# A change to a kernel

A Trainium2 kernel in raw Bass. Each change is traced through the code before it is run; then its result is given, and at the end why.

## The inputs

From the reference program:

~~~python
kernel_name = 'mk_gnn_preln_d2_gnn_r32_e87aa8'
~~~

The reference program's inputs, by name, type and shape:

~~~text
x: float32 [3125, 96]
src: int32 [53125]
dst: int32 [53125]
edge_attr_32: float32 [53125, 32]
L0_gnn_W: float32 [96, 96]
L0_gnn_B: float32 [96, 96]
L1_gnn_We: float32 [32, 96]
L1_gnn_be: float32 [96]
L1_gnn_W1: float32 [96, 96]
L1_gnn_b1: float32 [96]
L1_gnn_W2: float32 [96, 96]
L1_gnn_b2: float32 [96]
L1_gnn_gamma: float32 [96]
L1_gnn_beta: float32 [96]
~~~

## The kernel

This version passes the check below. Parts that the changes do not touch are left out, as marked.

~~~python
import concourse.bass as bass
from concourse import mybir
from contextlib import ExitStack
N_NODES = 3125
FEAT = 96
EDGE_FEAT = 32
N_EDGES = 53125
TILE = 128
TILES_PER_GROUP = 8
GROUP = TILE * TILES_PER_GROUP
N_GROUPS = -(-N_EDGES // GROUP)
N_TILES = N_GROUPS * TILES_PER_GROUP
# ... lines 13 to 15 left out
SLOTS = 4
ROUNDS = N_GROUPS // SLOTS
WINDOW = 80
N_WINDOWS = -(-N_NODES // WINDOW)
DENSE_K = SLOTS - 1
SRC_BUFFERS = 4
SRC_PITCH = N_NODES + N_NODES % 2
SRC_SHIFT = N_NODES // 2
assert GROUP <= 2048 and SRC_SHIFT < 2048 and N_NODES - SRC_SHIFT < 2048
PARTS = 125
PART_SPANS = ((0, 112), (112, PARTS))
BLOCKS = N_NODES // PARTS
ROW = FEAT + 1
BANK = 512
CHUNK_BLOCKS = BANK // ROW
N_CHUNKS = BLOCKS // CHUNK_BLOCKS
CHUNK_NODES = CHUNK_BLOCKS * PARTS
# ... lines 33 to 39 stand in the diff
def chunk_blocks(c):
    return slice(c * CHUNK_BLOCKS, (c + 1) * CHUNK_BLOCKS)
def gnn_two_layers(nc, x, src, dst, dst_grouped, edge_attr, w_neigh, w_self, w_edge, b_edge,
                   w1, b1, w2, b2, gamma, beta, out):
    fp32 = mybir.dt.float32
    i32 = mybir.dt.int32
# ... lines 46 to 54 left out
    with ExitStack() as ctx:
        def sb(name, shape, dt=fp32):
            return ctx.enter_context(nc.sbuf_tensor(name, shape, dt))
        def sem(name):
            return ctx.enter_context(nc.semaphore(name))
        x_sb = sb("x_sb", [PARTS, BLOCKS, FEAT])
        x_mid = sb("x_mid", [PARTS, BLOCKS, FEAT])
        h = sb("h", [PARTS, BLOCKS, FEAT])
        block_stats = sb("block_stats", [PARTS, BLOCKS, 6])
        mean_var = sb("mean_var", [PARTS, BLOCKS, 2])
        rstd = sb("rstd", [PARTS, BLOCKS])
        neg_mean_rstd = sb("neg_mean_rstd", [PARTS, BLOCKS])
# ... lines 67 to 73 stand in the diff
        dst_i = sb("dst_i", [TILE, N_TILES], i32)
        dst_f = sb("dst_f", [TILE, N_TILES])
        dst_rel = sb("dst_rel", [TILE, N_TILES])
        dst_pass = sb("dst_pass", [TILE, TILES_PER_GROUP])
        grp_i = sb("grp_i", [N_GROUPS, GROUP], i32)
        grp_min = sb("grp_min", [N_GROUPS, 1])
# ... lines 80 to 84 left out
        columns_i = sb("columns_i", [TILE, TILE], i32)
        columns_f = sb("columns_f", [TILE, TILE])
        windows_i = sb("windows_i", [TILE, N_WINDOWS], i32)
        windows_f = sb("windows_f", [TILE, N_WINDOWS])
        part_i = sb("part_i", [TILE, 1], i32)
        part_f = sb("part_f", [TILE, 1])
# ... lines 91 to 97 stand in the diff
        src_numbers = sb("src_numbers", [TILE, SRC_PITCH], fp16)
        src_onehot = sb("src_onehot", [TILE, SRC_BUFFERS, SRC_PITCH], fp16)
        dst_onehot = sb("dst_onehot", [TILE, TILES_PER_GROUP, WINDOW], fp16)
        src_numbers_i = src_onehot[:, 0:2, :].rearrange("p t n -> p (t n)").bitcast(i32)
        identity_h = sb("identity_h", [WINDOW, WINDOW], fp16)
        counts = sb("counts", [WINDOW, N_NODES], fp16)
        countsT = sb("countsT", [PARTS, BLOCKS, WINDOW], fp16)
        h_parts = [sb(f"h_part{i}", [PARTS, BLOCKS, ROW], bf16) for i in range(3)]
        gate_in = sb("gate_in", [1, 1], i32)
        gate_out = sb("gate_out", [1, 1], i32)
        w_neigh_sb = sb("w_neigh_sb", [ROW, ROW])
        w_self_sb = sb("w_self_sb", [FEAT, FEAT])
        w_edge_sb = sb("w_edge_sb", [EDGE_FEAT + 1, FEAT])
        w1_sb = sb("w1_sb", [FEAT, FEAT])
        w2_sb = sb("w2_sb", [FEAT, FEAT])
        vectors = sb("vectors", [FEAT, 4])
        bn_parts = sb("bn_parts", [FEAT, 2 * N_CHUNKS, 6])
        bn = sb("bn", [FEAT, 2])
        bn_scale = sb("bn_scale", [FEAT, 1])
# ... lines 117 to 123 stand in the diff
        edge_ps = [psum[:, 1 + half, 0:half_tiles * FEAT] for half in range(2)]
        def node_ps(c, width):
            return psum[0:PARTS, 3 + c, 0:CHUNK_BLOCKS * width].rearrange("p (b f) -> p b f", f=width)
        def half_columns(c, half):
            b0, b1_ = HALVES[half]
            return slice(c * CHUNK_NODES + b0 * PARTS, c * CHUNK_NODES + b1_ * PARTS)
        def half_ps(bank, half):
            b0, b1_ = HALVES[half]
            return psum[0:FEAT, bank, 0:(b1_ - b0) * PARTS]
        counts_ps = psum[0:WINDOW, 1:8, :].rearrange("d b n -> d (b n)")
        T_BLOCKS = 2 * BANK // WINDOW
        countsT_chunks = [(b, min(b + T_BLOCKS, BLOCKS)) for b in range(0, BLOCKS, T_BLOCKS)]
        def countsT_ps(n):
            b0, b1_ = countsT_chunks[n]
            bank = psum[0:PARTS, 1 + n, :].bitcast(fp16)
            return bank[:, 0:(b1_ - b0) * WINDOW].rearrange("s (b d) -> s b d", d=WINDOW)
        dense_ps = psum[0:ROW, 7, 2 * TILE:2 * TILE + WINDOW]
# ... lines 141 to 146 left out
        weights_loaded = sem("weights_loaded")
        edges_loaded = [sem(f"edges_loaded{k}") for k in range(SLOTS)]
        gathered = [[sem(f"gathered{layer}_{k}") for k in range(SLOTS)] for layer in range(2)]
        numbers_made = sem("numbers_made")
        borders_made = sem("borders_made")
        consts_made = sem("consts_made")
        dve_step = sem("dve_step")
        gate_passed = sem("gate_passed")
        slot_ready = sem("slot_ready")
# ... lines 156 to 158 left out
        h_dve = sem("h_dve")
        h_act = sem("h_act")
        table_written = [sem(f"table_written{layer}") for layer in range(2)]
        transposed = sem("transposed")
        hT_copied = sem("hT_copied")
# ... lines 164 to 168 left out
        onehot_ready = [sem(f"onehot_ready{layer}") for layer in range(2)]
        scattered = [sem(f"scattered{layer}") for layer in range(2)]
        src_numbered = sem("src_numbered")
        src_onehot_ready = sem("src_onehot_ready")
        src_onehot_free = sem("src_onehot_free")
        dst_onehot_ready = sem("dst_onehot_ready")
        counted = sem("counted")
        counts_copied = sem("counts_copied")
        countsT_done = sem("countsT_done")
        countsT_copied = sem("countsT_copied")
        dense_done = sem("dense_done")
        part_made = sem("part_made")
        rest_made = sem("rest_made")
        pass_shifted = sem("pass_shifted")
        pass_onehot = sem("pass_onehot")
        pass_scattered = sem("pass_scattered")
        sums_cleared = sem("sums_cleared")
        sums_done = sem("sums_done")
        neigh_done = sem("neigh_done")
        edge_terms = sem("edge_terms")
        summed = sem("summed")
        message_ready = sem("message_ready")
        hT_summed = sem("hT_summed")
        mm1_done = sem("mm1_done")
        r1_ready = sem("r1_ready")
        mm2_done = sem("mm2_done")
        h2_ready = sem("h2_ready")
        bn_var = sem("bn_var")
# ... lines 197 to 203 left out
        N_WEIGHTS = 10
        block = ctx.enter_context(nc.Block())
        @block.sync
        def _(sp):
            for c in range(N_CHUNKS):
                for p0, p1 in PART_SPANS:
                    sp.dma_start(x_sb[p0:p1, chunk_blocks(c)],
                                 node_major(x)[p0:p1, chunk_blocks(c)]).then_inc(x_loaded[c], 16)
            for layer in range(2):
                for c in range(N_CHUNKS):
                    sp.wait_ge(h_dve, layer * N_CHUNKS + c + 1)
                    sp.wait_ge(h_act, layer * N_CHUNKS + c + 1)
                    for p0, p1 in PART_SPANS:
# ... lines 217 to 223 stand in the diff
                for k in range(SLOTS):
                    sp.wait_ge(edge_terms, (r - 1) * SLOTS + k + 1)
                    sp.dma_start(edges[0:EDGE_FEAT, k, :],
                                 edge_attr[bass.ds(r * SLOTS + k, 1)].rearrange("g f e -> (g f) e")
                                 ).then_inc(edges_loaded[k], 16)
            for c in range(N_CHUNKS):
                sp.wait_ge(out_ready, c + 1)
                for p0, p1 in PART_SPANS:
                    sp.dma_start(node_major(out)[p0:p1, chunk_blocks(c)],
                                 x_mid[p0:p1, chunk_blocks(c)]).then_inc(out_written, 16)
            for written in (*table_written, out_written):
                sp.wait_ge(written, 32 * N_CHUNKS)
        @block.gpsimd
        def _(pool):
            nc.gpsimd.iota(columns_i[:], pattern=[[1, TILE]], base=0, channel_multiplier=0)
            nc.gpsimd.iota(windows_i[:], pattern=[[WINDOW, N_WINDOWS]], base=0, channel_multiplier=0)
            nc.gpsimd.iota(part_i[:], pattern=[[0, 1]], base=0, channel_multiplier=1)
            nc.gpsimd.drain().then_inc(numbers_made, 1)
# ... lines 242 to 250 stand in the diff
                    pool.wait_ge(slot_ready, layer * N_GROUPS + r * SLOTS + k + 2)
                    nc.gpsimd.tensor_tensor(gate_out[:], gate_in[:], gate_in[:],
                                            ALU.add).then_inc(gate_passed, 1)
                for j in range(TILES_PER_GROUP):
                    nc.gpsimd.indirect_dma_start(
                        out=rows[:, k, j, 0:FEAT], out_offset=None, in_=tables[layer],
                        in_offset=bass.IndirectOffsetOnAxis(ap=slot_idx[:, k, j:j + 1], axis=0),
                    ).then_inc(gathered[layer][k], 16)
            pool.wait_ge(table_written[0], 32 * N_CHUNKS)
            for k in range(DENSE_K):
# ... lines 261 to 277 left out
        def _(dve):
            steps = [0]
            def chained(instruction):
                steps[0] += 1
                instruction.then_inc(dve_step, 1)
                dve.wait_ge(dve_step, steps[0])
            def statistics(features, c):
                blocks = range(c * CHUNK_BLOCKS, (c + 1) * CHUNK_BLOCKS)
                for b in blocks:
                    last = nc.vector.bn_stats(block_stats[:, b], features[:, b])
                chained(last)
                for b in blocks:
                    last = nc.vector.bn_aggr(mean_var[:, b], block_stats[:, b])
                last.then_inc(var_ready, 1)
            def normalise(features, c, layer):
# ... lines 293 to 298 left out
                for b in own:
                    last = nc.vector.tensor_scalar(h[:, b], features[:, b], mean_var[:, b, 0:1], 0.0,
                                                   ALU.subtract, ALU.max)
                chained(last)
                for b in own:
                    last = nc.vector.tensor_scalar(h[:, b], h[:, b], rstd[:, b:b + 1], None, ALU.mult)
                last.then_inc(h_dve, 1)
            nc.vector.memset(eps_col[:], EPS).then_inc(consts_made, 1)
            for c in range(N_CHUNKS):
                dve.wait_ge(x_loaded[c], 32)
                statistics(x_sb, c)
                if c > 0:
                    normalise(x_sb, c - 1, 0)
            normalise(x_sb, N_CHUNKS - 1, 0)
# ... lines 313 to 333 stand in the diff
            nc.vector.tensor_reduce(grp_max[:], grp_i[:], AX, ALU.max)
            chained(nc.vector.memset(grp_odd[:], 0.0))
            for c in range(N_CHUNKS - 1):
                nc.vector.tensor_scalar(grp_odd[:, 1:2], part_f[0:N_GROUPS], float(CHUNK_ROUNDS[c][1] * SLOTS),
                                        float(CHUNK_NODES), ALU.is_ge, ALU.mult)
                chained(nc.vector.drain())
                chained(nc.vector.tensor_tensor(grp_odd[:, 0:1], grp_odd[:, 0:1], grp_odd[:, 1:2], ALU.add))
            chained(nc.vector.tensor_tensor(grp_odd[:, 2:3], grp_min[:], grp_odd[:, 0:1], ALU.is_lt))
            chained(nc.vector.tensor_tensor(grp_odd[:, 3:4], grp_max[:], grp_min[:], ALU.subtract))
            chained(nc.vector.tensor_scalar(grp_odd[:, 3:4], grp_odd[:, 3:4], float(WINDOW), None, ALU.is_ge))
            chained(nc.vector.tensor_tensor(grp_odd[:, 3:4], grp_odd[:, 3:4], grp_odd[:, 2:3], ALU.add))
# ... lines 345 to 347 left out
            chained(nc.vector.tensor_copy(dst_f[:], dst_i[:]))
            chained(nc.vector.memset(dst_f[:, LAST_TILE:], -1e6))
            chained(nc.vector.tensor_copy(dst_f[0:LAST_ROWS, LAST_TILE:], dst_i[0:LAST_ROWS, LAST_TILE:]))
            dve.wait_ge(starts_done, 1)
            nc.vector.tensor_tensor(
                dst_rel[:].rearrange("p (g t) -> p g t", t=TILES_PER_GROUP),
                dst_f[:].rearrange("p (g t) -> p g t", t=TILES_PER_GROUP),
                starts_ps.rearrange("p (g o) -> p g o", o=1).to_broadcast(
                    [TILE, N_GROUPS, TILES_PER_GROUP]), ALU.subtract)
# ... lines 357 to 371 stand in the diff
                for half in range(2):
                    tiles = slice(half * half_tiles, (half + 1) * half_tiles)
# ... lines 374 to 426 stand in the diff
                        nc.vector.tensor_tensor(
                            dst_pass[:], dst_f[:, group_tiles],
# ... lines 429 to 437 stand in the diff
                chained(nc.vector.drain())
                if layer == 0:
                    sums_ready_c = nc.vector.drain()
                    sums_ready_c.then_inc(sums_done, 1)
                    here = chunk_blocks(c)
                    dve.wait_ge(neigh_done, c + 1)
                    chained(nc.vector.tensor_scalar(degree[:, here], node_ps(c, ROW)[:, :, FEAT], 1.0, None, ALU.max))
                    chained(nc.vector.reciprocal(degree[:, here], degree[:, here]))
                    for b in range(CHUNK_BLOCKS):
                        node_b = c * CHUNK_BLOCKS + b
                        last = nc.vector.scalar_tensor_tensor(
                            x_mid[:, node_b], node_ps(c, ROW)[:, b, 0:FEAT], degree[:, node_b:node_b + 1],
                            x_mid[:, node_b], ALU.mult, ALU.add)
                    chained(last)
                    statistics(x_mid, c)
                    if c == 0:
                        dve.wait_ge(table_written[0], 32 * N_CHUNKS)
                        dve.wait_ge(transposed, 2 * N_CHUNKS)
                        if not general:
                            dve.wait_ge(part_made, 3)
                    normalise(x_mid, c, 1)
                else:
                    dve.wait_ge(hT_copied, 4 * N_CHUNKS)
                    here = slice(c * CHUNK_NODES, (c + 1) * CHUNK_NODES)
                    nc.vector.tensor_tensor(hT[:, here], hT[:, here], sums[1][0:FEAT, here],
                                            ALU.add).then_inc(hT_summed, 1)
                    for half in range(2):
                        dve.wait_ge(mm2_done, 2 * c + half + 1)
                        cols = h2T[:, half_columns(c, half)]
                        chained(nc.vector.tensor_scalar(cols, half_ps(5 + half, half), b2_col, None, ALU.add))
# ... lines 468 to 477 stand in the diff
                    for c in range(N_CHUNKS):
                        finish_chunk(layer, c, general)
                else:
# ... lines 481 to 491 stand in the diff
            for layer in range(2):
                before = steps[0]
                with dve.If(odd):
                    run_layer(layer, general=True)
                after = steps[0]
                steps[0] = before
                with dve.Else():
                    run_layer(layer, general=False)
                assert steps[0] == after
# ... lines 501 to 506 left out
            nc.vector.tensor_tensor(bn_shift[:], beta_col, bn_shift[:], ALU.subtract).then_inc(bn_ready, 1)
            for c in range(N_CHUNKS):
                dve.wait_ge(result_done, c + 1)
                nc.vector.tensor_tensor(x_mid[:, chunk_blocks(c)], x_mid[:, chunk_blocks(c)],
                                        node_ps(c, FEAT), ALU.add).then_inc(out_ready, 1)
        @block.scalar
        def _(act):
            act.dma_start(src_idx[:, 0:N_TILES], src).then_inc(src_loaded, 16)
            act.dma_start(src_idx[:, N_TILES:], src[:, 0:SLOTS * TILES_PER_GROUP]).then_inc(src_loaded, 16)
            act.dma_start(grp_i[:], dst_grouped).then_inc(grp_loaded, 16)
            act.dma_start(dst_i[:], dst).then_inc(dst_loaded, 16)
            def deviations(layer, c):
                act.wait_ge(var_ready, layer * N_CHUNKS + c + 1)
                nc.scalar.activation(rstd[:, chunk_blocks(c)], mean_var[:, chunk_blocks(c), 1], ACT.Sqrt,
                                     bias=eps_col[0:PARTS]).then_inc(std_ready, 1)
            def normalise(features, layer, c):
                act.wait_ge(std_inv, layer * N_CHUNKS + c + 1)
                for b in range(c * CHUNK_BLOCKS + DVE_BLOCKS, (c + 1) * CHUNK_BLOCKS):
                    last = nc.scalar.activation(h[:, b], features[:, b], ACT.Relu, bias=neg_mean_rstd[:, b:b + 1],
                                                scale=rstd[:, b:b + 1])
                last.then_inc(h_act, 1)
            def copy_transposed(layer):
                for n in range(2 * N_CHUNKS):
                    c, half = divmod(n, 2)
                    act.wait_ge(transposed, layer * 2 * N_CHUNKS + n + 1)
                    nc.scalar.copy(hT[:, half_columns(c, half)],
                                   half_ps(T_BANKS[n % 4], half)).then_inc(hT_copied, 1)
            act.wait_ge(consts_made, 1)
            for c in range(N_CHUNKS):
                deviations(0, c)
                normalise(x_sb, 0, c)
            for dst_ap, src_ap in ((w_self_sb[:], w_self), (w_edge_sb[0:EDGE_FEAT], w_edge),
                                   (w_edge_sb[EDGE_FEAT:], b_edge), (w1_sb[:], w1), (w2_sb[:], w2),
                                   (b1_col, b1), (b2_col, b2), (gamma_col, gamma), (beta_col, beta)):
# ... lines 541 to 553 stand in the diff
                act.wait_ge(countsT_done, r + 1)
                for n, (b0, b1_) in enumerate(countsT_chunks):
                    last = nc.scalar.copy(countsT[:, b0:b1_], countsT_ps(n))
                last.then_inc(countsT_copied, 1)
            def finish_features(c):
                deviations(1, c)
                normalise(x_mid, 1, c)
# ... lines 561 to 572 stand in the diff
            act.wait_ge(self_done, N_CHUNKS)
            copy_transposed(1)
            def relu_messages(group):
                for half in range(2):
                    tiles = slice(half * half_tiles, (half + 1) * half_tiles)
                    act.wait_ge(summed, 2 * group + half + 1)
                    nc.scalar.activation(message[:, tiles], message[:, tiles], ACT.Relu).then_inc(message_ready, 1)
# ... lines 580 to 584 left out
            act.wait_ge(weights_loaded, 16 * N_WEIGHTS)
# ... lines 586 to 604 left out
        def _(pe):
            def transpose_h(layer):
                for n in range(2 * N_CHUNKS):
                    c, half = divmod(n, 2)
                    b0, b1_ = HALVES[half]
                    pe.wait_ge(h_dve, layer * N_CHUNKS + c + 1)
                    pe.wait_ge(h_act, layer * N_CHUNKS + c + 1)
                    if n >= 4:
                        pe.wait_ge(hT_copied, layer * 2 * N_CHUNKS + n - 3)
                    for b in range(b0, b1_):
                        last = nc.tensor.transpose(
                            half_ps(T_BANKS[n % 4], half)[:, (b - b0) * PARTS:(b - b0 + 1) * PARTS],
# ... lines 617 to 639 stand in the diff
                group = r * SLOTS + k
                if layer == 0:
                    lhs, lhs_there = (lambda j: rows[:, k, j, :]), (gathered[0][k], (r + 1) * 16 * TILES_PER_GROUP)
                    halfway = None
                else:
                    pe.wait_ge(edges_loaded[k], (r + 1) * 16)
                    for j in range(TILES_PER_GROUP):
                        half, place = divmod(j, half_tiles)
                        last = nc.tensor.matmul(edge_ps[half][:, place * FEAT:(place + 1) * FEAT],
                                                edges[:, k, j * TILE:(j + 1) * TILE], w_edge_sb[:],
                                                start=True, stop=True)
                    last.then_inc(edge_terms, 1)
                    lhs, lhs_there = (lambda j: message[:, j, :]), (message_ready, 2 * group + 1)
                    halfway = (message_ready, 2 * group + 2)
                width = ROW if layer == 0 else FEAT
# ... lines 655 to 666 stand in the diff
                    for b in range(CHUNK_BLOCKS):
                        first = (c * CHUNK_BLOCKS + b) * PARTS
                        last = nc.tensor.matmul(node_ps(c, ROW)[:, b, :], sums[0][:, first:first + PARTS],
                                                w_neigh_sb[:], start=True, stop=True)
                    last.then_inc(neigh_done, 1)
                else:
                    pe.wait_ge(hT_summed, c + 1)
                    for half in range(2):
                        nc.tensor.matmul(half_ps(3 + half, half), w1_sb[:], hT[:, half_columns(c, half)],
                                         start=True, stop=True).then_inc(mm1_done, 1)
                    for half in range(2):
                        pe.wait_ge(r1_ready, 2 * c + half + 1)
                        if c > 0:
                            pe.wait_ge(h2_ready, 2 * c)
                        nc.tensor.matmul(half_ps(5 + half, half), w2_sb[:], r1T[:, half_columns(c, half)],
                                         start=True, stop=True).then_inc(mm2_done, 1)
            def count_edges(r):
                pe.wait_ge(dst_onehot_ready, r + 1)
                for j in range(TILES_PER_GROUP):
                    pe.wait_ge(src_onehot_ready, r * TILES_PER_GROUP + j + 1)
                    for first in range(0, N_NODES, BANK):
                        here = slice(first, min(first + BANK, N_NODES))
                        last = nc.tensor.matmul(counts_ps[:, here], dst_onehot[:, j, :],
                                                src_onehot[:, j % SRC_BUFFERS, here],
                                                start=(j == 0), stop=(j == TILES_PER_GROUP - 1))
                    last.then_inc(src_onehot_free, 1)
                nc.tensor.drain().then_inc(counted, 1)
            def transpose_counts(r):
                pe.wait_ge(counts_copied, r + 1)
                for n, (b0, b1_) in enumerate(countsT_chunks):
                    for b in range(b0, b1_):
                        last = nc.tensor.transpose(countsT_ps(n)[:, b - b0, :],
                                                   counts[:, b * PARTS:(b + 1) * PARTS], identity_h[:])
                last.then_inc(countsT_done, 1)
            def multiply_counts(r):
                pe.wait_ge(part_made, 3)
                pe.wait_ge(countsT_copied, r + 1)
                for b in range(BLOCKS):
                    for i, part in enumerate(h_parts):
                        last = nc.tensor.matmul(dense_ps, part[:, b, :], countsT[:, b, :],
                                                start=(b == 0 and i == 0), stop=(b == BLOCKS - 1 and i == 2))
                last.then_inc(dense_done, 1)
            def dense_round(r):
                count_edges(r)
                scatter_group(0, r, 0, general=False)
                transpose_counts(r)
                scatter_group(0, r, 1, general=False)
                multiply_counts(r)
# ... lines 715 to 726 stand in the diff
                    for c in range(N_CHUNKS):
# ... lines 728 to 733 stand in the diff
                            else:
                                for k in range(SLOTS):
                                    scatter_group(layer, r, k, general=False)
                        finish_chunk(layer, c)
            for c in range(N_CHUNKS):
                pe.wait_ge(resultT_ready, c + 1)
                for b in range(CHUNK_BLOCKS):
                    first = (c * CHUNK_BLOCKS + b) * PARTS
                    last = nc.tensor.transpose(node_ps(c, FEAT)[:, b, :], r1T[:, first:first + PARTS],
                                               identity[0:FEAT, 0:FEAT])
                last.then_inc(result_done, 1)
# ... lines 745 to 778 left out
~~~

## The check

Each version is built for the chip and then run in the instruction-level simulator with its race detector on. The run must end, and the outputs must be finite and agree with the reference within bounds. A version can fail by a data race, a semaphore race, a deadlock, NaN or inf, wrong values, a read of memory that it has not written, or a refusal by the build. The simulator fills memory that was never written with NaN and refuses most reads of bytes that still belong to an earlier tile.

## Change 1, to the kernel above

~~~diff
--- before.py
+++ after.py
@@ -33,7 +33,7 @@
 ROUNDS_PER_CHUNK = 3
 CHUNK_ROUNDS = [(c * ROUNDS_PER_CHUNK, min((c + 1) * ROUNDS_PER_CHUNK, ROUNDS)) for c in range(N_CHUNKS)]
 HALVES = [(0, (CHUNK_BLOCKS + 1) // 2), ((CHUNK_BLOCKS + 1) // 2, CHUNK_BLOCKS)]
-DVE_BLOCKS = 2
+DVE_BLOCKS = 1
 EPS = 1e-5
 assert N_GROUPS == SLOTS * ROUNDS and BLOCKS * PARTS == N_NODES and LAST_TILE == N_TILES - 1
 assert N_CHUNKS * CHUNK_BLOCKS == BLOCKS and CHUNK_ROUNDS[-1][1] == ROUNDS
@@ -67,7 +67,9 @@
         degree = sb("degree", [PARTS, BLOCKS])
         hT = sb("hT", [FEAT, N_NODES])
         r1T = sb("r1T", [FEAT, N_NODES])
-        h2T = sb("h2T", [FEAT, N_NODES])
+        h2T_space = sb("h2T_space", [TILE, N_NODES])
+        h2T = h2T_space[0:FEAT]
+        h_rest = h2T_space[0:PARTS, 0:BLOCKS * FEAT].rearrange("p (b f) -> p b f", f=FEAT)
         sums = [sb(f"sums{layer}", [ROW, N_NODES + WINDOW]) for layer in range(2)]
         src_idx = sb("src_idx", [TILE, N_TILES + SLOTS * TILES_PER_GROUP], i32)
         slot_idx = sb("slot_idx", [TILE, SLOTS, TILES_PER_GROUP], i32)
@@ -91,7 +93,7 @@
         identity = sb("identity", [TILE, TILE])
         ones = sb("ones", [N_GROUPS, TILE])
         rows = sb("rows", [TILE, SLOTS, TILES_PER_GROUP, ROW])
-        onehot = sb("onehot", [TILE, TILES_PER_GROUP, WINDOW])
+        onehot = [sb(f"onehot{i}", [TILE, TILES_PER_GROUP, WINDOW]) for i in range(2)]
         message = sb("message", [TILE, TILES_PER_GROUP, FEAT])
         edges = sb("edges", [EDGE_FEAT + 1, SLOTS, GROUP])
         src_f = sb("src_f", [TILE, N_TILES])
@@ -117,7 +119,7 @@
         bn_shift = sb("bn_shift", [FEAT, 1])
         eps_col = sb("eps_col", [TILE, 1])
         psum = ctx.enter_context(nc.psum_tensor("psum", [TILE, 8, BANK], fp32))
-        columns_ps = psum[:, 0, 2 * TILE:2 * TILE + WINDOW]
+        window_ps = [[psum[:, 0, 0:WINDOW], psum[:, bank, 2 * TILE:2 * TILE + WINDOW]] for bank in (6, 7)]
         starts_ps = psum[:, 0, TILE:TILE + N_GROUPS]
         odd_ps = psum[:, 0, TILE + N_GROUPS:TILE + N_GROUPS + 1]
         half_tiles = TILES_PER_GROUP // 2
@@ -217,7 +219,6 @@
                         sp.dma_start(node_major(tables[layer])[p0:p1, chunk_blocks(c)],
                                      h[p0:p1, chunk_blocks(c)]).then_inc(table_written[layer], 16)
                 if layer == 0:
-                    sp.wait_ge(consts_made, 1)
                     for k in range(SLOTS):
                         sp.dma_start(edges[0:EDGE_FEAT, k, :], edge_attr[k]).then_inc(edges_loaded[k], 16)
             with sp.Fori(1, ROUNDS) as r:
@@ -242,9 +243,13 @@
             nc.gpsimd.memset(gate_in[:], 0).then_inc(gate_passed, 1)
             nc.gpsimd.iota(src_numbers_i, pattern=[[1, SRC_PITCH]], base=-SRC_SHIFT, channel_multiplier=0)
             nc.gpsimd.drain().then_inc(numbers_made, 1)
-            nc.gpsimd.memset(sums[0][:], 0.0)
-            nc.gpsimd.memset(sums[1][:], 0.0)
-            nc.gpsimd.drain().then_inc(sums_cleared, 1)
+            pool.wait_ge(numbers_made, 2)
+            nc.gpsimd.tensor_copy(src_numbers[:], src_numbers_i).then_inc(src_numbered, 1)
+            pool.wait_ge(src_numbered, 1)
+            nc.gpsimd.memset(edges[EDGE_FEAT:, :, :], 1.0).then_inc(sums_cleared, 1)
+            for layer in range(2):
+                pool.wait_ge(sums_cleared, layer + 1)
+                nc.gpsimd.memset(sums[layer][:], 0.0).then_inc(sums_cleared, 1)
             def gather_group(layer, r, k):
                 if k % 2 == 0:
                     pool.wait_ge(gate_passed, (layer * N_GROUPS + r * SLOTS + k) // 2 + 1)
@@ -313,21 +318,28 @@
             dve.wait_ge(src_loaded, 32)
             nc.vector.tensor_copy(slot_idx[:].rearrange("p s t -> p (s t)"),
                                   src_idx[:, 0:SLOTS * TILES_PER_GROUP]).then_inc(slot_ready, SLOTS)
+            nc.vector.tensor_scalar(src_f[:], src_idx[:, 0:N_TILES], float(SRC_SHIFT), None, ALU.subtract)
+            chained(nc.vector.memset(ones[:], 1.0))
+            dve.wait_ge(src_numbered, 1)
+            def source_onehot(tile, n):
+                return nc.vector.tensor_scalar(src_onehot[:, n % SRC_BUFFERS], src_numbers[:], src_f[:, tile], None,
+                                               ALU.is_equal).then_inc(src_onehot_ready, 1)
+            for j in range(SRC_BUFFERS):
+                tile = DENSE_K * TILES_PER_GROUP + j
+                source_onehot(slice(tile, tile + 1), j)
             chained(nc.vector.memset(w_neigh_sb[:], 0.0))
-            nc.vector.memset(ones[:], 1.0).then_inc(src_onehot_free, SRC_BUFFERS)
+            nc.vector.drain().then_inc(src_onehot_free, SRC_BUFFERS)
             nc.vector.memset(w_neigh_sb[FEAT:ROW, FEAT:ROW], 1.0).then_inc(borders_made, 1)
             nc.vector.memset(rows[:, :, :, FEAT:ROW], 1.0)
             for i, part in enumerate(h_parts):
                 nc.vector.memset(part[:, :, FEAT:ROW], 1.0 if i == 0 else 0.0)
-            nc.vector.tensor_scalar(src_f[:], src_idx[:, 0:N_TILES], float(SRC_SHIFT), None, ALU.subtract)
             dve.wait_ge(numbers_made, 1)
             nc.vector.tensor_copy(windows_f[:], windows_i[:])
-            nc.vector.tensor_copy(columns_ps, columns_i[:, 0:WINDOW])
             nc.vector.tensor_copy(columns_f[:], columns_i[:])
             chained(nc.vector.tensor_copy(part_f[:], part_i[:]))
             nc.vector.tensor_scalar(identity[:], columns_f[:], part_f[:], None, ALU.is_equal)
-            chained(nc.vector.memset(edges[EDGE_FEAT:, :, :], 1.0))
-            nc.vector.tensor_copy(identity_h[:], identity[0:WINDOW, 0:WINDOW])
+            nc.vector.tensor_scalar(identity_h[:], columns_f[0:WINDOW, 0:WINDOW], part_f[0:WINDOW], None,
+                                    ALU.is_equal)
             nc.vector.drain().then_inc(consts_made, 1)
             dve.wait_ge(grp_loaded, 16)
             nc.vector.tensor_reduce(grp_min[:], grp_i[:], AX, ALU.min)
@@ -357,15 +369,18 @@
             nc.vector.tensor_copy(starts_i[:], starts_ps[0:1])
             chained(nc.vector.tensor_copy(odd_i[:], odd_ps[0:1]))
             nc.vector.drain().then_inc(routing_ready, 1)
-            for c in range(N_CHUNKS):
-                dve.wait_ge(self_done, c + 1)
-                nc.vector.tensor_tensor(x_mid[:, chunk_blocks(c)], x_sb[:, chunk_blocks(c)], node_ps(c, FEAT),
-                                        ALU.add).then_inc(self_added, 1)
-            def make_onehot(dst_of_edge, made=onehot):
+            def make_onehot(dst_of_edge, made):
                 shape = [TILE, TILES_PER_GROUP, WINDOW]
                 return nc.vector.tensor_tensor(
-                    made[:], columns_ps.rearrange("p (o n) -> p o n", o=1).to_broadcast(shape),
+                    made[:], columns_f[:, 0:WINDOW].rearrange("p (o n) -> p o n", o=1).to_broadcast(shape),
                     dst_of_edge.rearrange("p (t o) -> p t o", o=1).to_broadcast(shape), ALU.is_equal)
+            make_onehot(dst_rel[:, DENSE_K * TILES_PER_GROUP:SLOTS * TILES_PER_GROUP],
+                        dst_onehot).then_inc(dst_onehot_ready, 1)
+            def add_self_terms():
+                for c in range(N_CHUNKS):
+                    dve.wait_ge(self_done, c + 1)
+                    nc.vector.tensor_tensor(x_mid[:, chunk_blocks(c)], x_sb[:, chunk_blocks(c)], node_ps(c, FEAT),
+                                            ALU.add).then_inc(self_added, 1)
             def add_edge_terms(group, k, r):
                 dve.wait_ge(gathered[1][k], (r + 1) * 16 * TILES_PER_GROUP)
                 dve.wait_ge(edge_terms, group + 1)
@@ -374,53 +389,61 @@
                     nc.vector.tensor_tensor(
                         message[:, tiles], rows[:, k, tiles, 0:FEAT],
                         edge_ps[half].rearrange("p (t f) -> p t f", f=FEAT), ALU.add).then_inc(summed, 1)
-            def add_window(layer, start, made=psum[0:ROW, 0, 0:WINDOW]):
+            def add_window(layer, start, made):
                 window = sums[layer][:, bass.ds(start, WINDOW)]
-                return nc.vector.tensor_tensor(window, window, made, ALU.add)
-            def dense_onehots(r):
+                return nc.vector.tensor_tensor(window, window, made[0:ROW], ALU.add)
+            def dense_onehots(r, tiles):
                 group = r * SLOTS + DENSE_K
-                make_onehot(dst_rel[:, bass.ds(group * TILES_PER_GROUP, TILES_PER_GROUP)],
-                            dst_onehot).then_inc(dst_onehot_ready, 1)
-                for j in range(TILES_PER_GROUP):
+                if 0 in tiles:
+                    make_onehot(dst_rel[:, bass.ds(group * TILES_PER_GROUP, TILES_PER_GROUP)],
+                                dst_onehot).then_inc(dst_onehot_ready, 1)
+                for j in tiles:
                     dve.wait_ge(src_onehot_free, r * TILES_PER_GROUP + j + 1)
-                    nc.vector.tensor_scalar(
-                        src_onehot[:, j % SRC_BUFFERS], src_numbers[:],
-                        src_f[:, bass.ds(group * TILES_PER_GROUP + j, 1)], None,
-                        ALU.is_equal).then_inc(src_onehot_ready, 1)
+                    source_onehot(bass.ds(group * TILES_PER_GROUP + j, 1), j)
             def split_features():
                 for i in range(2):
                     dve.wait_ge(part_made, i + 1)
-                    nc.vector.tensor_tensor(x_sb[:], (h, x_sb)[i][:], h_parts[i][:, :, 0:FEAT],
+                    nc.vector.tensor_tensor(h_rest[:], (h, h_rest)[i][:], h_parts[i][:, :, 0:FEAT],
                                             ALU.subtract).then_inc(rest_made, 1)
-            def dense_round(r, first=False):
-                dense_onehots(r)
+            def dense_round(r, first=False, last=False):
+                dense_onehots(r, range(SRC_BUFFERS, TILES_PER_GROUP))
+                group_onehot(0, r, 0)
+                group_onehot(0, r, 1)
                 if first:
                     split_features()
-                for k in range(DENSE_K):
-                    scatter_group(0, r, k, general=False)
-                    if k == 1:
-                        group = r * SLOTS + DENSE_K
-                        start = dve.value_load(starts_i[0:1, bass.ds(group, 1)], min_val=0, max_val=N_NODES - 1)
-                        dve.wait_ge(dense_done, r + 1)
-                        add_window(0, start, dense_ps).then_inc(slot_ready, 1)
+                scatter_group(0, r, 0, general=False)
+                group_onehot(0, r, 2)
+                scatter_group(0, r, 1, general=False)
+                start = group_start(r * SLOTS + DENSE_K)
+                dve.wait_ge(dense_done, r + 1)
+                add_window(0, start, dense_ps).then_inc(slot_ready, 1)
+                if not last:
+                    dense_onehots(r + 1, range(SRC_BUFFERS))
+                scatter_group(0, r, 2, general=False)
             def refill_slot(group, k):
                 nc.vector.tensor_copy(
                     slot_idx[:, k, :],
                     src_idx[:, bass.ds((group + SLOTS) * TILES_PER_GROUP, TILES_PER_GROUP)]
                 ).then_inc(slot_ready, 1)
+            def group_onehot(layer, r, k):
+                group_tiles = bass.ds((r * SLOTS + k) * TILES_PER_GROUP, TILES_PER_GROUP)
+                make_onehot(dst_rel[:, group_tiles], onehot[k % 2]).then_inc(onehot_ready[layer], 1)
+            def group_start(group):
+                return dve.value_load(starts_i[0:1, bass.ds(group, 1)], min_val=0, max_val=N_NODES - 1)
             def scatter_group(layer, r, k, general):
                 group = r * SLOTS + k
                 group_tiles = bass.ds(group * TILES_PER_GROUP, TILES_PER_GROUP)
                 if not general:
-                    start = dve.value_load(starts_i[0:1, bass.ds(group, 1)], min_val=0, max_val=N_NODES - 1)
-                    make_onehot(dst_rel[:, group_tiles]).then_inc(onehot_ready[layer], 1)
+                    start = group_start(group)
+                    if layer == 1:
+                        group_onehot(layer, r, k)
                 if layer == 1:
                     add_edge_terms(group, k, r)
                     if not general:
                         refill_slot(group, k)
                 if not general:
                     dve.wait_ge(scattered[layer], (r * DENSE_K + k if layer == 0 else group) + 1)
-                    add_window(layer, start)
+                    add_window(layer, start, window_ps[layer][k % 2])
                 else:
                     with dve.Fori(0, N_WINDOWS) as w:
                         passes = (layer * N_GROUPS + group) * N_WINDOWS + w
@@ -429,9 +452,9 @@
                             windows_f[:, bass.ds(w, 1)].to_broadcast([TILE, TILES_PER_GROUP]),
                             ALU.subtract).then_inc(pass_shifted, 1)
                         dve.wait_ge(pass_shifted, passes + 1)
-                        make_onehot(dst_pass[:]).then_inc(pass_onehot, 1)
+                        make_onehot(dst_pass[:], onehot[0]).then_inc(pass_onehot, 1)
                         dve.wait_ge(pass_scattered, passes + 1)
-                        add_window(layer, w * WINDOW)
+                        add_window(layer, w * WINDOW, window_ps[layer][0])
                 if layer == 0 or general:
                     refill_slot(group, k)
             def finish_chunk(layer, c, general):
@@ -468,10 +491,11 @@
                         nc.vector.bn_stats(bn_parts[:, 2 * c + half, :], cols).then_inc(h2_ready, 1)
             odd = dve.value_load(odd_i[0:1, 0:1], min_val=0, max_val=2 * N_GROUPS)
             dve.wait_ge(weights_loaded, 16 * N_WEIGHTS)
-            dve.wait_ge(sums_cleared, 1)
-            dve.wait_ge(src_numbered, 1)
+            dve.wait_ge(sums_cleared, 3)
             def run_layer(layer, general):
                 if general:
+                    if layer == 0:
+                        add_self_terms()
                     with dve.Fori(0, ROUNDS) as r:
                         for k in range(SLOTS):
                             scatter_group(layer, r, k, general=True)
@@ -481,11 +505,16 @@
                     for c, (r0, r1) in enumerate(CHUNK_ROUNDS):
                         if layer == 0 and c == 0:
                             dense_round(0, first=True)
+                            add_self_terms()
                             r0 = 1
-                        with dve.Fori(r0, r1) as r:
-                            if layer == 0:
+                        if layer == 0 and c == N_CHUNKS - 1:
+                            assert r1 == r0 + 1
+                            dense_round(r0, last=True)
+                        elif layer == 0:
+                            with dve.Fori(r0, r1) as r:
                                 dense_round(r)
-                            else:
+                        else:
+                            with dve.Fori(r0, r1) as r:
                                 for k in range(SLOTS):
                                     scatter_group(layer, r, k, general=False)
                         finish_chunk(layer, c, general)
@@ -541,13 +570,10 @@
                 act.dma_start(dst_ap, src_ap).then_inc(weights_loaded, 16)
             act.wait_ge(borders_made, 1)
             act.dma_start(w_neigh_sb[0:FEAT, 0:FEAT], w_neigh).then_inc(weights_loaded, 16)
-            copy_transposed(0)
-            act.wait_ge(numbers_made, 2)
-            nc.scalar.copy(src_numbers[:], src_numbers_i).then_inc(src_numbered, 1)
             def round_part(i):
                 if i > 0:
                     act.wait_ge(rest_made, i)
-                nc.scalar.copy(h_parts[i][:, :, 0:FEAT], (h if i == 0 else x_sb)[:]).then_inc(part_made, 1)
+                nc.scalar.copy(h_parts[i][:, :, 0:FEAT], (h if i == 0 else h_rest)[:]).then_inc(part_made, 1)
             def copy_counts(r):
                 act.wait_ge(counted, r + 1)
                 nc.scalar.copy(counts[:], counts_ps[:, 0:N_NODES]).then_inc(counts_copied, 1)
@@ -561,12 +587,19 @@
             act.wait_ge(routing_ready, 1)
             odd = act.value_load(odd_i[0:1, 0:1], min_val=0, max_val=2 * N_GROUPS)
             with act.If(odd):
+                copy_transposed(0)
                 for c in range(N_CHUNKS):
                     finish_features(c)
             with act.Else():
+                act.wait_ge(h_dve, N_CHUNKS)
+                act.wait_ge(h_act, N_CHUNKS)
                 for i in range(3):
                     round_part(i)
                 for c, (r0, r1) in enumerate(CHUNK_ROUNDS):
+                    if c == 0:
+                        copy_counts(0)
+                        copy_transposed(0)
+                        r0 = 1
                     with act.Fori(r0, r1) as r:
                         copy_counts(r)
                     finish_features(c)
@@ -617,23 +650,25 @@
                             h[:, c * CHUNK_BLOCKS + b, :], identity[0:PARTS, 0:PARTS])
                     last.then_inc(transposed, 1)
             pe.wait_ge(consts_made, 2)
-            transpose_h(0)
             pe.wait_ge(diag_ready, 1)
             nc.tensor.matmul(starts_ps, ones[:], grp_diag[:], start=True, stop=True)
             nc.tensor.matmul(odd_ps, ones[:], grp_odd[:, 3:4], start=True, stop=True).then_inc(starts_done, 1)
-            pe.wait_ge(weights_loaded, 16 * N_WEIGHTS)
-            pe.wait_ge(hT_copied, 2 * N_CHUNKS)
-            for c in range(N_CHUNKS):
-                for b in range(CHUNK_BLOCKS):
-                    first = (c * CHUNK_BLOCKS + b) * PARTS
-                    last = nc.tensor.matmul(node_ps(c, FEAT)[:, b, :], hT[:, first:first + PARTS], w_self_sb[:],
-                                            start=True, stop=True)
-                last.then_inc(self_done, 1)
-            def scatter(width, lhs, counter, halfway=None):
+            def self_terms():
+                transpose_h(0)
+                pe.wait_ge(weights_loaded, 16 * N_WEIGHTS)
+                pe.wait_ge(hT_copied, 2 * N_CHUNKS)
+                for c in range(N_CHUNKS):
+                    for b in range(CHUNK_BLOCKS):
+                        first = (c * CHUNK_BLOCKS + b) * PARTS
+                        last = nc.tensor.matmul(node_ps(c, FEAT)[:, b, :], hT[:, first:first + PARTS],
+                                                w_self_sb[:], start=True, stop=True)
+                    last.then_inc(self_done, 1)
+                pe.wait_ge(self_added, N_CHUNKS)
+            def scatter(layer, width, lhs, place, counter, halfway=None):
                 for j in range(TILES_PER_GROUP):
                     if halfway and j == half_tiles:
                         pe.wait_ge(*halfway)
-                    last = nc.tensor.matmul(psum[0:width, 0, 0:WINDOW], lhs(j), onehot[:, j, :],
+                    last = nc.tensor.matmul(window_ps[layer][place][0:width], lhs(j), onehot[place][:, j, :],
                                             start=(j == 0), stop=(j == TILES_PER_GROUP - 1))
                 last.then_inc(counter, 1)
             def scatter_group(layer, r, k, general):
@@ -655,12 +690,12 @@
                 if not general:
                     pe.wait_ge(*lhs_there)
                     pe.wait_ge(onehot_ready[layer], (r * DENSE_K + k if layer == 0 else group) + 1)
-                    scatter(width, lhs, scattered[layer], halfway)
+                    scatter(layer, width, lhs, k % 2, scattered[layer], halfway)
                 else:
                     with pe.Fori(0, N_WINDOWS) as w:
                         pe.wait_ge(*lhs_there)
                         pe.wait_ge(pass_onehot, (layer * N_GROUPS + group) * N_WINDOWS + w + 1)
-                        scatter(width, lhs, pass_scattered, halfway)
+                        scatter(layer, width, lhs, 0, pass_scattered, halfway)
             def finish_chunk(layer, c):
                 if layer == 0:
                     pe.wait_ge(sums_done, c + 1)
@@ -715,12 +750,13 @@
                 scatter_group(0, r, 2, general=False)
             pe.wait_ge(routing_ready, 1)
             odd = pe.value_load(odd_i[0:1, 0:1], min_val=0, max_val=2 * N_GROUPS)
-            pe.wait_ge(self_added, N_CHUNKS)
             for layer in range(2):
                 if layer == 1:
                     transpose_h(1)
                     pe.wait_ge(hT_copied, 4 * N_CHUNKS)
                 with pe.If(odd):
+                    if layer == 0:
+                        self_terms()
                     with pe.Fori(0, ROUNDS) as r:
                         for k in range(SLOTS):
                             scatter_group(layer, r, k, general=True)
@@ -728,6 +764,10 @@
                         finish_chunk(layer, c)
                 with pe.Else():
                     for c, (r0, r1) in enumerate(CHUNK_ROUNDS):
+                        if layer == 0 and c == 0:
+                            dense_round(0)
+                            self_terms()
+                            r0 = 1
                         with pe.Fori(r0, r1) as r:
                             if layer == 0:
                                 dense_round(r)
~~~

### Trace

1. The diff, in order.
- `DVE_BLOCKS` goes 2 to 1.
- `h2T` becomes a view of `h2T_space`, beside `h_rest`.
- `onehot` becomes two buffers.
- `columns_ps` goes; `window_ps` is added: layer 0 uses bank 0 columns 0:80 and bank 6 columns 256:336, layer 1 uses bank 0 and bank 7.
- SP drops `wait_ge(consts_made, 1)`.
- Pool takes the `src_numbers` copy, the border memset of `edges`, and a counted `sums_cleared`.
- DVE makes four `src_onehot` tiles and one `dst_onehot` at the start.
- `add_self_terms` moves after round 0. `dense_onehots` is split, its first four tiles now made in the previous round. The last round is peeled.
- ACT moves `copy_transposed(0)` after `copy_counts(0)`, and splits features earlier.
- PE moves `transpose_h(0)` and the self terms into `self_terms()`, after `dense_round(0)`. `scatter` takes a place.

2. Sizes. N_GROUPS = ceil(53125/1024) = 52, ROUNDS = 13, BLOCKS = 25, ROW = 97, CHUNK_BLOCKS = 5, N_CHUNKS = 5. CHUNK_ROUNDS = (0,3), (3,6), (6,9), (9,12), (12,13). `assert r1 == r0 + 1` holds for 12, 13. `counts_ps` covers columns 0:3125 of banks 1 to 7, so bank 3 and all of bank 6 are inside, with 53 columns of bank 7. `node_ps(c)` is bank 3 + c.

3. Space. `onehot` adds 8·80·4 = 2560 bytes per partition; `h2T_space` takes the bytes per partition of the old `h2T`. `h_rest` needs 2400 of 3125 columns. The total cannot be formed from the printed lines.

4. Pool start. Is `src_numbers_i`, which aliases `src_onehot` buffers 0 and 1, read after the first one-hot overwrites it? Pool waits `numbers_made` 2, copies, and increments `src_numbered`; DVE waits `src_numbered` 1 before `source_onehot`. Closed. Pool's SBUF copy and memsets touch no PSUM. `edges[EDGE_FEAT:]` is partition 32, and SP's DMAs write partitions 0 to 31, so dropping the SP wait exposes no shared bytes. DVE waits `sums_cleared` 3, the third of three chained increments, before any `sums` add.

5. Source one-hot slots. DVE adds 4 to `src_onehot_free`. Round 0, j=4 waits 5, so one PE release; buffer 0 is then free. Round 1, j=0 waits 9 = 4 + 5, so tile 4 of round 0 is released, again buffer 0. Readiness after round r is 4 + 8(r+1); the last round adds 4, total 104 = 13·8. `dst_onehot_ready` is 1 + 12 = 13. The counts agree. `dst_onehot` is rewritten only after `dense_done` r+1, behind the count matmuls on PE, whose matmuls complete in program order by the Trainium skill's TensorE page.

6. Window one-hots. k=0 and k=1 are made first; k=2 rewrites `onehot[0]` after `scatter_group(0, r, 0)` has waited on `scattered`. The next round's two follow the waits for k=1 and k=2. No overwrite there. Layer 1 makes each one after the previous group's add, so either place is free by then.

7. Bank 6 inside a round. Does scatter k=1 overwrite counts not yet copied? PE runs `transpose_counts(r)` before it, which waits `counts_copied` r+1. Does `count_edges(r+1)` overwrite the window before DVE reads it? It waits `dst_onehot_ready` r+2, produced by DVE after `add_window` for k=1 and for `dense_ps`. Closed between rounds.

8. After round 0, however, PE runs `self_terms()` first. DVE's order is: add k=0 (bank 0), `group_onehot` k=2, add k=1 (bank 6, 256:336), wait `dense_done`, add `dense_ps` (bank 7), then `dense_onehots(1, ...)`. PE's last wait on DVE before `self_terms` is `onehot_ready` 3 in scatter k=2. That increment precedes the bank 6 and bank 7 reads.

9. Do waits in `self_terms` cover those reads? They are `h_dve` and `h_act` of layer 0 (both old), `hT_copied`, and `weights_loaded`. `hT_copied` comes from ACT, which runs `round_part`, `copy_counts(0)`, `copy_transposed(0)`; its DVE dependence is `rest_made` from `split_features`, before `scatter_group(0, 0, 0)`. Nothing carries DVE's bank 6 or 7 reads. PE then writes `node_ps(3, FEAT)`, bank 6 columns 0:480, and `node_ps(4, FEAT)`, bank 7 columns 0:480, both covering 256:336 on partitions 0 to 124. `pe.wait_ge(self_added, N_CHUNKS)` stands after those matmuls. The write and the read of the same bytes are unordered.

10. The second place is a chunk's end. DVE's `dense_round(2)` issues `dense_onehots(3, range(4))` before `finish_chunk`. So `dst_onehot_ready` is 4 and `src_onehot_ready` reaches 28 before DVE reads `node_ps(0, ROW)`. PE's `finish_chunk(0, 0)` waits `sums_done` 1, writes bank 3, increments `neigh_done`, then enters `count_edges(3)`: the waits are 4, then 25, both already met. Its matmul for columns 1024:1536 writes bank 3 with `start=True`.

11. Meanwhile DVE waits `neigh_done` 1 and reads bank 3 in the degree `tensor_scalar`, then after a chained reciprocal in five `scalar_tensor_tensor` calls. Does any PE wait follow those reads? Tiles 0 to 3 need nothing further from DVE, and `counts_copied` comes only after all counting. Before the change the `dst_onehot_ready` of round 3 was issued after `finish_chunk`, which ordered it; that edge is lost. The same holds at c=1, 2 and 3, banks 4, 5 and 6. The Trainium skill's PSUM page says a TensorE write beside a VectorE access in one bank and quadrant is a collision with no arbitration, and asks for a semaphore guard by bank.

12. Could a hang come earlier? ACT's `copy_counts(0)` needs `counted`, PE needs tiles 4 to 7 from DVE, which precede `split_features`; `multiply_counts` needs `part_made` 3, and the DVE subtractions have no wait of their own on PE. ACT then copies transposes that PE makes after round 0. `add_self_terms` on DVE waits for these after the round. No cycle. `h` is rewritten only behind `transposed` 10 and `part_made` 3.

13. Weighing. Startup and round-internal handoffs close. Two orders are missing: self terms against the round 0 window reads in banks 6 and 7, met first, and next-round counts against the chunk's `node_ps` reads, where PE can proceed at once after `neigh_done`. The bank 3 case is the more likely overlap in time, since DVE starts reading just as PE starts rewriting. A race detector should report one of them before values are compared.

Verdict before the run: it fails with a data race (chance of passing: 5 in 100).

### Result

The version failed with a data race.

~~~text
RaceCondition: Single-core race (core 0)
READ(sums0) without proper synchronization with prior op WRITE(sums0) which is DVE instruction #121, but this READ is only synchronized with DVE instructions through #120.
Prior Instruction I-1228 : DVE TensorTensor out=[dt.float32@sums0_set:R[DVE_tmp_1231][[3205, 97], [1, 80]]] in=[dt.float32@sums0_set:R[DVE_tmp_1231][[3205, 97], [1, 80]], dt.float32@psum_set:[[4096, 97], [1, 80]]] op=AluOpType.add 
Current Instruction I-1245 : DVE TensorTensor out=[dt.float32@sums0_set:R[DVE_tmp_1248][[3205, 97], [1, 80]]] in=[dt.float32@sums0_set:R[DVE_tmp_1248][[3205, 97], [1, 80]], dt.float32@psum_set+3328:[[4096, 97], [1, 80]]] op=AluOpType.add 
~~~

## Trying a fix

The prior add reads `psum_set` at offset 0, so it is k=0 in bank 0. The current add reads +3328 = 6·512 + 256, so it is k=1. Both one-hots are now made before the k=0 add, so `scattered` 2 no longer follows that add: synchronization ends at DVE #120, before #121. The `dense_ps` add and the k=2 add lack the same edge. Each needs the previous add complete. `slot_ready` already counts the refills and the dense add: 4r+5, 4r+6, 4r+7; `chained` counts statically, so it does not fit a loop. Steps 8 to 11 found two further lost edges. `dst_onehot_ready` 2 follows the round 0 reads of banks 6 and 7, and `var_ready` follows each chunk's `node_ps` reads.

~~~diff
--- before.py
+++ after.py
@@ -417,4 +417,5 @@
                 start = group_start(r * SLOTS + DENSE_K)
                 dve.wait_ge(dense_done, r + 1)
+                dve.wait_ge(slot_ready, (r + 1) * SLOTS + 2)
                 add_window(0, start, dense_ps).then_inc(slot_ready, 1)
                 if not last:
@@ -444,4 +445,6 @@
                 if not general:
                     dve.wait_ge(scattered[layer], (r * DENSE_K + k if layer == 0 else group) + 1)
+                    if layer == 0:
+                        dve.wait_ge(slot_ready, (r + 1) * SLOTS + (0, 1, 3)[k])
                     add_window(layer, start, window_ps[layer][k % 2])
                 else:
@@ -705,4 +708,5 @@
                                                 w_neigh_sb[:], start=True, stop=True)
                     last.then_inc(neigh_done, 1)
+                    pe.wait_ge(var_ready, N_CHUNKS + c + 1)
                 else:
                     pe.wait_ge(hT_summed, c + 1)
@@ -767,4 +771,5 @@
                         if layer == 0 and c == 0:
                             dense_round(0)
+                            pe.wait_ge(dst_onehot_ready, 2)
                             self_terms()
                             r0 = 1
~~~

Before round r `slot_ready` stands at 4 + 4r, so the three counts name exactly the preceding add or the refill behind it, and DVE has already issued each. The PE waits form no cycle: DVE makes the round 1 one-hot before the self terms, and `var_ready` needs only `neigh_done` and DVE's own work. The remaining risk is a fault in left-out lines, such as the banks of `T_BANKS` or the SBUF total, and it is moderate. Chance of passing: 77 in 100.

The patched version passed the check.

The run confirms the patch as a whole; no hunk was tested alone, and the version was not run on a chip. It cures the `sums0` fault. The `var_ready` wait also waits for the chunk's statistics, and it stands at the last chunk and on the general path, where no counting follows. It gives up the overlap of that work with the next counting. The k=0 wait, 4r+4, adds nothing. No further place to mend shows.

## Why change 1 failed

The deciding rule comes from the message: on one engine too, an add that reads a window must be ordered after the completion of an earlier add that may have written those bytes. The Trainium skill's VectorE page agrees that queue order alone does not make such a read safe. Before the change, each window one-hot for k=0, 1 and 2 was issued after the previous add, so its round trip through PE carried that completion. The dense add is the exception: its one-hots were made at the start of the round, so it had no such edge after the k=1 add before the change either. That version passed the check; nothing printed shows whether those two windows overlapped.

Chip harm is unclear. That page measured one intervening DVE op as enough, and `refill_slot` and `group_onehot(0, r, 2)` lie between the reported pair. In the last round the dense and k=2 adds have no DVE datapath op between them, and their windows may overlap (not run).

The trace in hindsight. The verdict, a data race, was right, but by a wrong cause: steps 8 to 11 decided it with PE against DVE in PSUM, while the message names two DVE adds on `sums0`. Step 6 tested the moved one-hots only for overwriting, not for the order they had given the adds.

Step 13 is false twice. "round-internal handoffs close": k=0 to k=1 is open. "Two orders are missing": the order between the adds on `sums0` is missing as well, and it comes before both in round 0. Its forecast that the race detector would report one of its two PSUM orders also failed.

By the code, both PSUM orders named in steps 8 to 11 are missing in the failing version, though the run did not report them. The patched version supplies them with `pe.wait_ge(dst_onehot_ready, 2)` and `pe.wait_ge(var_ready, N_CHUNKS + c + 1)`.

To carry over. When a one-hot or other producer is hoisted ahead of an in-place accumulation, check whether its round trip through another engine was the only completion edge between successive adds to overlapping SBUF windows on the same engine.
